# A change to a kernel

A Trainium2 kernel in raw Bass. Each change is traced through the code before it is run; then its result is given, and at the end why.

## The reference

~~~python
import numpy as np
import jax
import jax.numpy as jnp
def _softmax(x, axis=-1):
    return jax.nn.softmax(x, axis=axis)
def _gelu(x):
    return jax.nn.gelu(x, approximate=True)
def _silu(x):
    return jax.nn.silu(x)
def _sigmoid(x):
    return jax.nn.sigmoid(x)
def _layernorm(x, axis=-1, eps=1e-05):
    m = jnp.mean(x, axis=axis, keepdims=True)
    v = jnp.var(x, axis=axis, keepdims=True)
    return (x - m) / jnp.sqrt(v + eps)
def _scatter_add(tgt, idx, src, axis=0):
    return tgt.at[idx].add(src)
def _segment_sum(src, seg, n):
    return jax.ops.segment_sum(src, seg, n)
kernel_name = 'mk_gnn_preln_d2_gnn_r8_2c0e8a'
def setup_inputs(seed: int=0):
    np.random.seed(seed)
    _w = jnp.asarray
    def _rec_inputs():
        import jax
        import jax.numpy as jnp
        _gk = jax.random.key(seed)
        x = -0.0001126 + 1 * jax.random.normal(jax.random.fold_in(_gk, 1), (3750, 256), jnp.float32)
        _s = jax.random.randint(jax.random.fold_in(_gk, 2), (30000,), 0, 3750, jnp.int32)
        _d = jax.random.randint(jax.random.fold_in(_gk, 3), (30000,), 0, 3750, jnp.int32)
        _loop = jnp.arange(3750, dtype=jnp.int32)
        src = jnp.concatenate([_s, _d, _loop])
        dst = jnp.concatenate([_d, _s, _loop])
        _o = jnp.argsort(dst, stable=True)
        src = src[_o]
        dst = dst[_o]
        edge_type_8 = jax.random.randint(jax.random.fold_in(_gk, 13), (63750,), 0, 8, jnp.int32)
        return (x, src, dst, edge_type_8)
    x, src, dst, edge_type_8 = _rec_inputs()
    def _L0_gnn_setup():
        import jax, jax.numpy as jnp
        import numpy as np
        N_NODES = 3750
        N_EDGES = 60000
        IN_FEAT = 256
        OUT_FEAT = 256
        N_RELS = 8
        N_HEADS = 4
        HEAD_DIM = OUT_FEAT // N_HEADS
        LEAKY_SLOPE = 0.2
        key = jax.random.key(seed)
        ks = jax.random.split(key, 8)
        inputs = jax.random.normal(ks[0], (N_NODES, IN_FEAT), dtype=jnp.float32)
        conv_weights = jax.random.normal(ks[1], (N_RELS, N_HEADS, IN_FEAT, HEAD_DIM), dtype=jnp.float32) * (1.0 / np.sqrt(IN_FEAT))
        attn_l = jax.random.normal(ks[2], (N_RELS, N_HEADS, HEAD_DIM), dtype=jnp.float32) * 0.1
        attn_r = jax.random.normal(ks[3], (N_RELS, N_HEADS, HEAD_DIM), dtype=jnp.float32) * 0.1
        h_bias = jax.random.normal(ks[4], (OUT_FEAT,), dtype=jnp.float32) * 0.02
        edge_src = jax.random.randint(ks[5], (N_EDGES,), 0, N_NODES, dtype=jnp.int32)
        edge_dst = jax.random.randint(ks[6], (N_EDGES,), 0, N_NODES, dtype=jnp.int32)
        edge_type = jax.random.randint(ks[7], (N_EDGES,), 0, N_RELS, dtype=jnp.int32)
        return {'inputs': inputs, 'conv_weights': conv_weights, 'attn_l': attn_l, 'attn_r': attn_r, 'h_bias': h_bias, 'edge_src': edge_src, 'edge_dst': edge_dst, 'edge_type': edge_type}
    _L0_gnn_all = _L0_gnn_setup()
    _L0_gnn_in = {k: v for k, v in _L0_gnn_all.items() if k in ('conv_weights', 'attn_l', 'attn_r', 'h_bias')}
    del _L0_gnn_all
    def _L1_gnn_setup():
        import jax, jax.numpy as jnp
        import numpy as np
        N_NODES = 6250
        N_EDGES = 100000
        IN_CH = 256
        HID_CH = 256
        OUT_CH = 256
        N_LAYERS = 3
        key = jax.random.key(seed)
        ks = jax.random.split(key, 8)
        s_in = 1.0 / np.sqrt(IN_CH)
        s_h = 1.0 / np.sqrt(HID_CH)
        return {'x': jax.random.normal(ks[0], (N_NODES, IN_CH), dtype=jnp.float32), 'W_in': jax.random.normal(ks[1], (IN_CH, HID_CH), dtype=jnp.float32) * s_in, 'b_in': jnp.zeros((HID_CH,), dtype=jnp.float32), 'W_agg': jax.random.normal(ks[2], (N_LAYERS, HID_CH, HID_CH), dtype=jnp.float32) * s_h, 'W_self': jax.random.normal(ks[3], (N_LAYERS, HID_CH, HID_CH), dtype=jnp.float32) * s_h, 'b_hid': jnp.zeros((N_LAYERS, HID_CH), dtype=jnp.float32), 'W_out': jax.random.normal(ks[4], (HID_CH, OUT_CH), dtype=jnp.float32) * s_h, 'b_out': jnp.zeros((OUT_CH,), dtype=jnp.float32), 'edge_index': jax.random.randint(ks[5], (2, N_EDGES), 0, N_NODES, dtype=jnp.int64)}
    _L1_gnn_all = _L1_gnn_setup()
    _L1_gnn_in = {k: v for k, v in _L1_gnn_all.items() if k in ('W_in', 'b_in', 'W_agg', 'W_self', 'b_hid', 'W_out', 'b_out')}
    del _L1_gnn_all
    return {'x': x, 'src': src, 'dst': dst, 'edge_type_8': edge_type_8, 'L0_gnn_conv_weights': _L0_gnn_in['conv_weights'], 'L0_gnn_attn_l': _L0_gnn_in['attn_l'], 'L0_gnn_attn_r': _L0_gnn_in['attn_r'], 'L0_gnn_h_bias': _L0_gnn_in['h_bias'], 'L1_gnn_W_in': _L1_gnn_in['W_in'], 'L1_gnn_b_in': _L1_gnn_in['b_in'], 'L1_gnn_W_agg': _L1_gnn_in['W_agg'], 'L1_gnn_W_self': _L1_gnn_in['W_self'], 'L1_gnn_b_hid': _L1_gnn_in['b_hid'], 'L1_gnn_W_out': _L1_gnn_in['W_out'], 'L1_gnn_b_out': _L1_gnn_in['b_out']}
def reference(x, src, dst, edge_type_8, L0_gnn_conv_weights, L0_gnn_attn_l, L0_gnn_attn_r, L0_gnn_h_bias, L1_gnn_W_in, L1_gnn_b_in, L1_gnn_W_agg, L1_gnn_W_self, L1_gnn_b_hid, L1_gnn_W_out, L1_gnn_b_out):
    import jax
    import jax.numpy as jnp
    def _L0_gnn_ref(inputs, conv_weights, attn_l, attn_r, h_bias, edge_src, edge_dst, edge_type):
        import jax, jax.numpy as jnp
        import numpy as np
        N_NODES = 3750
        N_EDGES = 60000
        IN_FEAT = 256
        OUT_FEAT = 256
        N_RELS = 8
        N_HEADS = 4
        HEAD_DIM = OUT_FEAT // N_HEADS
        LEAKY_SLOPE = 0.2
        feat_all = jnp.einsum('ni,rhid->rnhd', inputs, conv_weights)
        feat_src_e = feat_all[edge_type, edge_src]
        feat_dst_e = feat_all[edge_type, edge_dst]
        el = jnp.sum(feat_src_e * attn_l[edge_type], axis=-1)
        er = jnp.sum(feat_dst_e * attn_r[edge_type], axis=-1)
        e = jax.nn.leaky_relu(el + er, negative_slope=LEAKY_SLOPE)
        m = jax.ops.segment_max(e, edge_dst, num_segments=N_NODES)
        ex = jnp.exp(e - m[edge_dst])
        denom = jax.ops.segment_sum(ex, edge_dst, num_segments=N_NODES)
        alpha = ex / denom[edge_dst]
        h = jax.ops.segment_sum(alpha[..., None] * feat_src_e, edge_dst, num_segments=N_NODES)
        h = h.reshape(N_NODES, OUT_FEAT) + h_bias
        return h
    def _L1_gnn_ref(x, W_in, b_in, W_agg, W_self, b_hid, W_out, b_out, edge_index):
        import jax, jax.numpy as jnp
        import numpy as np
        N_NODES = 6250
        N_EDGES = 100000
        IN_CH = 256
        HID_CH = 256
        OUT_CH = 256
        N_LAYERS = 3
        n = x.shape[0]
        dst = edge_index[0]
        src = edge_index[1]
        n_layers = W_agg.shape[0]
        h = x @ W_in + b_in
        deg = jax.ops.segment_sum(jnp.ones_like(dst, dtype=h.dtype), dst, num_segments=n)
        deg = jnp.maximum(deg, 1.0)[:, None]
        for l in range(n_layers):
            agg = jax.ops.segment_sum(h[src], dst, num_segments=n) / deg
            h = jax.nn.relu(agg @ W_agg[l] + h @ W_self[l] + b_hid[l])
        return h @ W_out + b_out
    edge_index = jnp.stack([src, dst])
    h = jnp.maximum(_layernorm(x, axis=-1), 0.0)
    x = x + _L0_gnn_ref(h, L0_gnn_conv_weights, L0_gnn_attn_l, L0_gnn_attn_r, L0_gnn_h_bias, src, dst, edge_type_8)
    h = jnp.maximum(_layernorm(x, axis=-1), 0.0)
    x = x + _L1_gnn_ref(h, L1_gnn_W_in, L1_gnn_b_in, L1_gnn_W_agg, L1_gnn_W_self, L1_gnn_b_hid, L1_gnn_W_out, L1_gnn_b_out, edge_index)
    return x
_drawn_inputs = setup_inputs
def setup_inputs(seed=0):
    import zlib
    import numpy as np
    out = dict(_drawn_inputs(seed))
    spreads = {'L1_gnn_b_in': (0.0, 0.1), 'L1_gnn_b_hid': (0.0, 0.1), 'L1_gnn_b_out': (0.0, 0.1)}
    factors = {'L0_gnn_h_bias': 3.257}
    for name, (base, spread) in spreads.items():
        noise = np.random.default_rng([zlib.crc32(name.encode()), seed]).standard_normal(out[name].shape)
        drawn = base * np.exp(spread * noise) if base else spread * noise
        out[name] = jnp.asarray(drawn.astype(out[name].dtype))
    for name, factor in factors.items():
        out[name] = (out[name] * factor).astype(out[name].dtype)
    return out
~~~

## The kernel

This version passes the check below. Parts that the changes do not touch are left out, as marked.

~~~python
import concourse.bass as bass
from concourse import mybir
from collections import namedtuple
from contextlib import ExitStack, nullcontext
FP32 = mybir.dt.float32
BF16 = mybir.dt.bfloat16
F16 = mybir.dt.float16
I16 = mybir.dt.int16
I32 = mybir.dt.int32
ALU = mybir.AluOpType
ACT = mybir.ActivationFunctionType
AX = mybir.AxisListType
P = 128
N, E, F, R, H, D = 3750, 63750, 256, 8, 4, 64
LAYERS = 3
K2 = F // P
NBLK = (N + P - 1) // P
NC = 8
CW = 4 * P
NP = NC * CW
NTAB = (NBLK + 1) * P
RH = R * H
U, G = 12, 3
QT = 4
NQT = U // QT
UH = U * H
TB = U * G
# ... lines 28 to 31 left out
CT, CR = 7, 4
T = CT * P
# ... lines 34 to 40 stand in the diff
WK, CQ = 16, 512
NQ = P // WK
NREAL = -(-N // WK)
NTW = NBLK * P // WK
W1, W2 = NREAL - 2 * SUBS, 2
BLOCK_W = [6 if b == 0 else 5 for b in range(NBLK)]
# ... lines 47 to 53 left out
ERB, CHB = 2, 3
# ... lines 55 to 57 left out
KB = 5
WLEN = 9600
Build = namedtuple("Build", "free pair evicted")
class Chain:
    def __init__(self, eng, sem, before=0):
        self.eng, self.sem, self.before, self.n = eng, sem, before, 0
    def link(self, ins):
        ins.then_inc(self.sem, 1)
        self.n += 1
        self.eng.wait_ge(self.sem, self.before + self.n)
def gnn_kernel(nc, x, src, dst, etype, conv_w, attn_l, attn_r, h_bias, w_in, b_in, w_agg, w_self,
               b_hid, w_out, b_out, out):
    ctx = ExitStack()
    with ctx:
        gat = ExitStack()
        def kept(name, shape, dt=FP32):
            return ctx.enter_context(nc.sbuf_tensor(name, shape, dt))
        def sb(name, shape, dt=FP32):
            return gat.enter_context(nc.sbuf_tensor(name, shape, dt))
        def dram(name, shape, dt=FP32):
            return nc.dram_tensor(name, shape, dt, kind="Internal").ap()
        names = {}
        phase_sems = []
        def sem(name):
            names[name] = names.get(name, 0) + 1
            s = nc.alloc_semaphore(f"{name}_{names[name]}")
            phase_sems.append(s)
            return s
        passed = nc.alloc_semaphore("passed")
        s_ga = [nc.alloc_semaphore(f"rows_gathered{g}") for g in range(G * NQT)]
        def end_phase():
            with nc.Block() as block:
                @block.gpsimd
                def _(pool):
                    for s in phase_sems:
                        pool.sem_clear(s)
            for s in phase_sems:
                nc.release_semaphore(s)
            phase_sems.clear()
        er_tab = dram("er_tab", [NTAB, RH])
        feat_tab = dram("feat_tab", [PADSRC * R + 1, FE])
        h_tab = dram("h_tab", [NP, RW])
        x1_tab = dram("x1_tab", [NP, F])
        y_tab = dram("y_tab", [NP, F])
        a_tab, res_tab = [dram(a, [ROWS * NQ, CQ], F16) for a in ("a_tab", "res_tab")]
# ... lines 103 to 112 stand in the diff
        work = sb("work", [P, WLEN])
        side = sb("side", [P, 4096])
# ... lines 115 to 121 left out
        idx_ring = sb("idx_ring", [P, TB], I32)
        io_i = sb("io_i", [P, P + 1], I32)
# ... lines 124 to 130 stand in the diff
        wlr = sb("wlr", [P, K2, 2 * RH])
        eps_c = sb("eps_c", [P, 1])
# ... lines 133 to 201 left out
        def wait_past(eng, s, count):
            if not isinstance(count, int) or count > 0:
                eng.wait_ge(s, count)
# ... lines 205 to 207 left out
        s_ld, s_xl, s_at = [nc.alloc_semaphore(a) for a in ("vectors_loaded", "all_x_loaded", "weights_in")]
# ... lines 209 to 213 left out
        key, dstm, srcr, typr = [hrow(i) for i in range(4)]
        raw = [hrow(4 + i).bitcast(I32) for i in range(4)]
        s_pad, s_rl, s_cv = sem("pads_set"), sem("rows_loaded"), sem("rows_converted")
# ... lines 217 to 277 left out
        def tile_ends(flag=None):
            s_fc, s_tp, s_br = sem("ends_picked"), sem("ends_turned"), sem("ends_rowed")
            with nc.Block() as block:
                @block.vector
                def _(dve):
                    with when(dve, flag):
                        dve.tensor_copy(first_c, key[:, :, 0]).then_inc(s_fc, 1)
                        dve.tensor_copy(last_c, key[:, :, P - 1]).then_inc(s_fc, 1)
                        dve.wait_ge(s_tp, 1)
                        for i, to in enumerate((base_r, last_r)):
                            dve.tensor_copy(to[:, 0:512], PS[0:1, 2 * i, :]).then_inc(s_br, 1)
                            dve.tensor_copy(to[:, 512:T], PS[0:1, 2 * i + 1, 0:T - 512]).then_inc(s_br, 1)
                        dve.wait_ge(s_br, 4)
                        dve.sem_inc(passed, 1)
                @block.tensor
                def _(pe):
                    with when(pe, flag):
                        pe.wait_ge(s_fc, 2)
                        for i, c1 in enumerate((first_c, last_c)):
                            for c in range(CT):
                                mm = pe.transpose(PS[0:1, 2 * i + c // 4, (c % 4) * P:(c % 4 + 1) * P],
                                                  c1[:, c:c + 1], ident[:, :])
                        mm.then_inc(s_tp, 1)
# ... lines 301 to 340 left out
        def sort_edges(flag, key_array, other_array):
# ... lines 342 to 351 left out
            s_z, s_l, s_e, s_a, s_pk, s_pp, s_pi, s_cp, s_is, s_sd, s_rl, s_rd = [sem(a) for a in (
# ... lines 353 to 356 left out
            with nc.Block() as block:
# ... lines 358 to 396 left out
                def _(dve):
                    with when(dve, flag):
# ... lines 399 to 427 left out
                        dve.sem_inc(passed, 1)
                        with dve.Fori(0, N) as v:
# ... lines 430 to 439 left out
                            dve.sem_inc(passed, 1)
# ... lines 441 to 452 left out
                        c = Chain(dve, s_rd)
                        for a, v in zip((key, dstm, srcr, typr), (N - 1, -1, PADSRC, 0)):
                            c.link(dve.memset(a[:, back_whole:CT, :], float(v)))
                        dve.wait_ge(s_rl, 16 * (back_whole + 1))
                        for i, a in enumerate((key, dstm, srcr, typr)):
                            c.link(dve.tensor_copy(a[:, 0:back_whole, :], back[:, 0:back_whole, :, i]))
                            c.link(dve.tensor_copy(a[0:back_rest, back_whole, :], back[0:back_rest, back_whole, :, i]))
        codeq, colq, quarter, fidx = hrow(4), hrow(5), hrow(6), hrow(7)
        quarter_i = hrow(8).bitcast(I32)
        scaled = stg[:, 5888:5888 + CR * P].rearrange("p (c j) -> p c j", c=CR)
        mk_all = stg[:, 6400:6400 + CR * MW].rearrange("p (c m j) -> p c m j", c=CR, m=3)
        dst16 = stg[:, 8000:8000 + CR * P // 2].bitcast(I16).rearrange("p (c j) -> p c j", c=CR)
        def tile_tables(c0, c1, flag=None):
            nc_ = c1 - c0
            cut_at = (c1 - c0) * P
            s_f, s_tt, s_te, s_mk, s_ms, s_bb = (sem("rows_made"), sem("rows_turned"), sem("tiles_made"),
                                                 sem("masks_made"), sem("masks_stored"), sem("base_spread"))
            cols = slice(c0, c1)
            cut = lambda a: a[:, cols, :]
            turned = (typr, dstm, fidx, codeq, colq)
            with nc.Block() as block:
# ... lines 474 to 531 left out
                def _(pool):
                    with when(pool, flag):
                        m = mk_all[:, 0:nc_, :, :]
                        k = scaled[:, 0:nc_, :]
                        c = Chain(pool, s_mk)
                        c.link(pool.tensor_scalar(k, cut(key), BIG, None, ALU.mult))
                        c.link(pool.memset(m[:, :, 0, 0:1], 0.0))
                        c.link(pool.tensor_tensor(m[:, :, 0, 1:P], k[:, :, 0:P - 1], k[:, :, 1:P], ALU.subtract))
# ... lines 540 to 546 stand in the diff
                        sp.wait_ge(s_mk, 6)
                        sp.dma_start(mask_tab[c0:c1, :, :].rearrange("c p n -> p c n"),
                                     mk_all[:, 0:nc_, :, :].rearrange("p c m j -> p c (m j)")).then_inc(s_ms, 16)
                        sp.dma_start(dst_tab[c0:c1, :, :].rearrange("c p j -> p c j"), dst16[:, 0:nc_, :]
                                     ).then_inc(s_ms, 16)
                        sp.wait_ge(s_ms, 32)
                        sp.sem_inc(passed, 1)
        tile_tables(0, CR)
        tile_tables(CR, CT, 0)
        s_w, s_wc, s_ws, s_ri, s_rw, s_xz = (sem("window_steps"), sem("windows_counted"), sem("window_sums"),
                                             sem("row_masks"), sem("row_masks_stored"), sem("x_zeroed"))
# ... lines 558 to 565 left out
        with nc.Block() as block:
            @block.vector
            def _(dve):
                dve.memset(x_all[:, NBLK - 1:32, :], 0.0).then_inc(s_xz, 1)
# ... lines 570 to 649 left out
            def _(sp):
# ... lines 651 to 657 left out
                sp.dma_start(bin_c[:, :], b_in.rearrange("(k p) -> p k", p=P),
                             allow_slow_non_contiguous=True).then_inc(s_ld, 16)
                sp.dma_start(bh_c[:, :, :], b_hid.rearrange("l (k p) -> p l k", p=P),
                             allow_slow_non_contiguous=True).then_inc(s_ld, 16)
# ... lines 662 to 685 left out
        s_bs, s_vr, s_sd, s_rs, s_hn, s_tp, s_ht, s_el, s_ee, s_et = [sem(x) for x in (
# ... lines 687 to 689 left out
        with nc.Block() as block:
# ... lines 691 to 770 left out
            def _(sp):
# ... lines 772 to 778 left out
                sp.wait_ge(s_et, 16 * NC)
# ... lines 780 to 784 left out
        ring = work[:, 0:TB * RW].rearrange("p (s f) -> p s f", s=TB)
# ... lines 786 to 790 left out
        hin = stg[:, 7936:7936 + 4 * RW].rearrange("p (b f) -> p b f", b=4)
        fout = stg[:, 7936:7936 + 2 * 2 * FE].rearrange("p (s r f) -> p s r f", s=2, r=2)
        b4 = lambda a: a.rearrange("p (b f) -> p b f", b=4)
        k2 = lambda a: a.rearrange("p (k n) -> p k n", k=K2)
# ... lines 795 to 801 stand in the diff
        outs = sb("outs", [P, G, RW])
        dcol = sb("dcol", [P, G])
        er_win = sb("er_win", [P, RH])
        er_sel = sb("er_sel", [P, G, UH])
# ... lines 806 to 810 left out
        cd = sb("cd", [UH, 2])
        rm = sb("rm", [1, RM])
        cs_row, cb_row, cn_row = (rm[:, 0:H * (U + 1)], rm[:, H * (U + 1):H * (2 * U + 1)], rm[:, H * (2 * U + 1):RM])
        a_row, p_row = [sb(a, [1, H * (U + 1)]) for a in ("a_row", "p_row")]
        q_row, c_row, d_row = [sb(a, [1, UH]) for a in ("q_row", "c_row", "d_row")]
# ... lines 816 to 826 stand in the diff
        (s_ix, s_gat, s_sa, s_sd, s_oh, s_db, s_ew, s_oT, s_er, s_sel, s_mk, s_c1, s_v, s_c2, s_r, s_c3, s_cd, s_c4,
         s_bk, s_ex, s_fx, s_rs, s_grp, s_ev, s_hs, s_kc, s_kp, s_dc) = [sem(a) for a in (
             "idx_ready", "quarter_summed", "quarters_scaled_act", "quarter_scaled_dve", "onehots_ready", "dst_loaded",
             "er_window_loaded", "onehotT_ready", "er_ready", "er_selected", "masks_loaded", "scores_ready",
# ... lines 831 to 841 stand in the diff
        def num(i, j, per, plus):
            return i * (G * per) + (j * per + plus)
# ... lines 844 to 849 left out
        X1_STEPS = 5
        s_xl = [sem(f"x_loaded{i}") for i in range(2)]
# ... lines 852 to 873 left out
        with nc.Block() as block:
            @block.gpsimd
            def _(pool):
                for q in range(4 * NBLK):
# ... lines 878 to 880 left out
                    pool.tensor_copy(fout[:, slot, :, F:FE],
                                     elr[:, b, 0, r * H:(r + 2) * H].rearrange("p (r h) -> p r h", r=2)).then_inc(s_el, 1)
                for slot in range(2):
                    pool.wait_ge(s_fs[slot], 16 * 2 * NBLK)
# ... lines 885 to 898 left out
                with when(pool, 2):
                    n = turns_of(pool)
                    with pool.Fori(0, n) as i:
                        for j in range(G):
                            gather(i, j)
                    for q in range(NQT):
# ... lines 905 to 911 stand in the diff
                    act.copy(idx_ring[:, q * QT:(q + 1) * QT], fidx_i[:, q * QT:(q + 1) * QT]).then_inc(s_ix, 1)
                w = 0
                for b in range(NBLK):
# ... lines 915 to 928 left out
                def weigh(i, j):
                    tiles = ring[:, j * U:(j + 1) * U, F:FE]
                    act.wait_ge(s_bk, num(i, j, 1, 1))
                    act.activation(tiles, by_head(BACK_PS).rearrange("p h t -> p t h"), ACT.Exp).then_inc(s_ex, 1)
                    act.activation(fac[:, 0:H], fac_x[:, 0:H], ACT.Exp).then_inc(s_fx, 1)
# ... lines 934 to 949 left out
                def step(i, j, last=False):
# ... lines 951 to 960 left out
                    if not last:
                        act.wait_ge(s_rs, num(i, j, 2, 2))
# ... lines 963 to 966 left out
                def turned(c):
                    act.wait_ge(s_t2, c + 1)
                    act.wait_ge(s_st, 16 * c + 16)
                    act.activation(k2(mid), BOUND, ACT.Relu).then_inc(s_ht, 1)
                def root(c):
                    act.wait_ge(s_vr, 4 * c + 4)
                    act.activation(std[:, 0, :], mv[:, 0, :, 1], ACT.Sqrt, bias=eps_c[:, :]).then_inc(s_sd2, 1)
                def rest(c):
                    act.wait_ge(s_wi, c + 1)
                    for f in range(K2):
                        act.activation(k2(h0)[:, f, :], BOUND[:, f, :], ACT.Identity, bias=bin_c[:, f:f + 1]
                                       ).then_inc(s_h0, 1)
                    for f in range(K2):
                        act.activation(hT[:, f, c * CW:(c + 1) * CW], BOUND[:, f, :], ACT.Identity,
                                       bias=bin_c[:, f:f + 1]).then_inc(s_h0, 1)
                    act.wait_ge(s_t3, c + 1)
                    act.activation(mid.rearrange("p (j n) -> p j n", j=2), BOUND, ACT.Copy).then_inc(s_tb, 1)
                def part(c):
# ... lines 985 to 987 left out
                    if c < NC:
# ... lines 989 to 991 left out
                weigh(0, 0)
# ... lines 993 to 999 stand in the diff
                        q = 4 * b + cc
# ... lines 1001 to 1023 left out
                def turn_ends(i, j):
# ... lines 1025 to 1027 left out
                    pe.transpose(F_PS, bw[:, 0:1], ident[0:UH, 0:UH]).then_inc(s_r, 1)
# ... lines 1029 to 1085 left out
                def part(c):
# ... lines 1087 to 1089 left out
                    pe.wait_ge(s_hn, 4 * d + 4)
                    pe.wait_ge(s_tb, d + 1)
# ... lines 1092 to 1094 left out
                    mm.then_inc(s_t2, 1)
                    pe.wait_ge(s_ht, d + 1)
                    pe.wait_ge(s_w, 16 * 4)
# ... lines 1098 to 1101 left out
                    mm.then_inc(s_wi, 1)
                    pe.wait_ge(s_h0, 4 * d + 4)
# ... lines 1104 to 1108 left out
                    mm.then_inc(s_t3, 1)
                pe.wait_ge(s_fe, 4 * NBLK)
# ... lines 1111 to 1114 left out
                turn_carries(0, 0).then_inc(s_cd, 1)
                turn_back(0, 0)
# ... lines 1117 to 1130 stand in the diff
                dve.sem_inc(s_gat, NQT)
                for s in (s_er, s_sel, s_ex, s_grp):
                    dve.sem_inc(s, 1)
                dve.sem_inc(s_ev, G)
                dve.sem_inc(s_in, 1)
# ... lines 1136 to 1149 left out
                def select(i, j):
# ... lines 1151 to 1159 left out
                    dve.tensor_reduce(by_head(er_sel[:, j, :]).rearrange("p h t -> p t h"),
                                      tsel[:, :, :, :].rearrange("p u r h -> p u h r"), AX.X, ALU.add).then_inc(s_sel, 1)
                CHAIN = 12
                def score(i, j):
# ... lines 1164 to 1170 left out
                    dve.scalar_tensor_tensor(sc[:, :], sc[:, :], SLOPE, sc[:, :], ALU.mult, ALU.max).then_inc(s_c1, 1)
# ... lines 1172 to 1180 left out
                def carry(i, j, first=False):
# ... lines 1182 to 1193 left out
                    c.link(dve.tensor_tensor(fac_x[:, 0:H], heads(c_row)[:, :, 0], fac_x[:, H:2 * H], ALU.subtract))
                    c.link(dve.tensor_copy(heads(a_row)[:, :, 0], heads(p_row)[:, :, U]))
                def bring(i, j):
                    dve.wait_ge(s_fx, num(i, j, 1, 1))
                    dve.wait_ge(s_grp, num(i, j, 1, 1))
# ... lines 1199 to 1205 stand in the diff
                        bring(*now)
                    c = Chain(dve, s_kc, num(i, j, CHAIN, 9))
                    c.link(dve.tensor_copy(cd[:, :], CD_PS))
# ... lines 1209 to 1252 left out
                def part(c):
                    if c == NC:
                        return
# ... lines 1256 to 1262 stand in the diff
                    heads = hin[:, :, 0:F].rearrange("p b (h d) -> p b h d", h=H)
                    k.link(dve.tensor_tensor(heads, heads, rden[:, :, 0:H].unsqueeze(3).to_broadcast([P, 4, H, D]), ALU.mult))
                    k.link(dve.tensor_tensor(b4(xc), b4(xc), hb_b[:, :].unsqueeze(1).to_broadcast([P, 4, F]), ALU.add))
                    k.link(dve.tensor_tensor(b4(xc), b4(xc), hin[:, :, 0:F], ALU.add))
                    rows = lambda b: b4(xc)[:, b, :]
                    ln_stats(dve, rows, c, 0, s_bs, s_vr)
                    wait_past(dve, s_t2, c)
                    ln_finish(dve, rows, c, 0, s_sd2, s_rs2, s_hn, hn)
                    dve.wait_ge(s_hn, 4 * c + 4)
                    dve.tensor_tensor(b4(xc), b4(xc), bout_b[:, :].unsqueeze(1).to_broadcast([P, 4, F]), ALU.add
                                      ).then_inc(s_xb, 1)
# ... lines 1274 to 1280 left out
                onehots(0, 0, 0)
                onehots(0, 0, 1)
# ... lines 1283 to 1289 stand in the diff
                             outs[:, 0:1, 0:CQ // 2].bitcast(F16).to_broadcast([P, NTW - NREAL, CQ])).then_inc(s_hz, 16)
                sp.dma_start(feat_tab[PADSRC * R:PADSRC * R + 1, :], pad_row[:, :]).then_inc(s_pr, 16)
                def load_x(c):
                    xc = b4(xb[c % 2])
                    if c == NC - 1:
# ... lines 1295 to 1304 left out
                sp.sem_inc(s_hs, 16 * G)
                sp.sem_inc(s_tb, 1)
                sp.sem_inc(s_st, 16)
# ... lines 1308 to 1311 left out
                def load_dst(i, j):
                    wait_past(sp, s_oT, num(i, j, 1, 0))
                    settle(sp, i)
                    sp.dma_start(dst_b, dst_tab.rearrange("(o c) p j -> o (c p j)", o=1)[
                        :, bass.ds(num(i, j, U * P, 0), U * P)].to_broadcast([P, U * P])).then_inc(s_db, 16)
# ... lines 1317 to 1336 left out
                def load_h(c, stores):
                    sp.wait_ge(s_hs, stores)
                    settle(sp, stores)
                    wait_past(sp, s_x1, X1_STEPS * c)
# ... lines 1341 to 1348 stand in the diff
                        sp.wait_ge(s_tb, c + 1)
                        sp.dma_start(y_rows[c - 1, :, :, :], b4(mid)).then_inc(s_st, 16)
                def reload(c):
                    if c + 2 < NC:
                        sp.wait_ge(s_sx, 16 * c + 16)
                        load_x(c + 2)
# ... lines 1355 to 1361 stand in the diff
                load_dst(0, 1)
                load_er(0, 1)
                sp.wait_ge(s_fm, 4 * NBLK)
                for to, w in ((win, w_in), (wout, w_out)):
                    sp.dma_start(to, w.rearrange("(k p) n -> p k n", p=P)).then_inc(s_w, 16)
                for to, w in ((wag, w_agg), (wse, w_self)):
                    sp.dma_start(to.rearrange("p l k n -> p (l k) n"),
                                 w.rearrange("l (k p) n -> p (l k) n", p=P)).then_inc(s_w, 16)
# ... lines 1370 to 1425 left out
        s_rt, s_as, s_rs = sem("rest_taken"), sem("counts_stored"), sem("rest_stored")
# ... lines 1427 to 1435 left out
        with nc.Block() as block:
# ... lines 1437 to 1457 left out
            def _(pe):
                with when(pe, 1):
                    with pe.Fori(0, REAL) as w:
# ... lines 1461 to 1471 left out
                        pe.sem_inc(passed, 1)
# ... lines 1473 to 1481 left out
            def _(sp):
                with when(sp, 1):
                    sp.sem_inc(s_as, 16)
                    sp.sem_inc(s_rs, 16)
                    with sp.Fori(0, REAL) as w:
# ... lines 1487 to 1489 left out
                        sp.dma_start(res_tab[bass.ds(w * P, P), :], counts[:, 1, :]).then_inc(s_rs, 16)
                    sp.wait_ge(s_as, REAL * 16 + 16)
                    sp.wait_ge(s_rs, REAL * 16 + 16)
# ... lines 1493 to 1495 left out
        cols_of = [min(CQ, N - u * CQ) for u in range(NQ)]
        blocks_of = [-(-n // P) for n in cols_of]
        PARTS = NBLK // KB
        SLOTS = 3
        y_sb = [kept(f"y_sb{i}", [P, NBLK, 3, F], BF16) for i in range(2)]
# ... lines 1501 to 1520 stand in the diff
        s_ot = [sem(f"out_stored{i}") for i in range(2)]
        with nc.Block() as block:
            @block.sync
            def _(sp):
                flag = sp.value_load(flags_i[0:1, 1:2], min_val=0, max_val=1)
                def load_y(j):
                    if j >= 2:
                        sp.wait_ge(s_y0, j - 1)
# ... lines 1529 to 1531 left out
                def load_a(ug, part):
# ... lines 1533 to 1538 stand in the diff
                load_y(0)
# ... lines 1540 to 1545 stand in the diff
                        if ug or part:
# ... lines 1547 to 1555 stand in the diff
                        sp.dma_start(rows_in[:, u % 2, 0:blocks_of[u], :],
                                     x1_tab[u * CQ:u * CQ + blocks_of[u] * P, :].rearrange("(b p) f -> p b f", p=P)
                                     ).then_inc(s_xl[u % 2], 16)
# ... lines 1559 to 1564 stand in the diff
                for j in range(PARTS):
                    act.wait_ge(s_yl[j % 2], 16 * (j // 2) + 16)
                    part = y_sb[0][:, j * KB:(j + 1) * KB, :, :]
                    act.activation(part[:, :, 0, :], rows_in[:, j % 2, :, :], ACT.Copy).then_inc(s_yh, 1)
                    act.wait_ge(s_yr, j + 1)
                    act.activation(part[:, :, 1, :], rows_in[:, j % 2, :, :], ACT.Copy).then_inc(s_ym, 1)
                for ug in range(NU):
                    l, u = divmod(ug, NQ)
                    n, nb = cols_of[u], blocks_of[u]
                    act.wait_ge(s_sum, ug + 1)
                    for f in range(K2):
                        act.activation(hT[:, f, u * CQ:u * CQ + n], mean[:, f, 0:n], ACT.Relu,
                                       bias=bh_c[:, l, f:f + 1]).then_inc(s_h, 1)
                    if l < LAYERS - 1:
                        act.wait_ge(s_rows, ug + 1)
                        to = y_sb[(l + 1) % 2][:, 4 * u:4 * u + nb, :, :]
                        act.activation(by_bank(to[:, :, 0, :]), rows_psum(nb), ACT.Copy).then_inc(s_hi, 1)
                        act.wait_ge(s_tf, ug + 1)
                        act.activation(to[:, :, 1, :], left[:, 0:nb, :], ACT.Copy).then_inc(s_mid, 1)
                    else:
                        act.wait_ge(s_tf, ug + 1)
# ... lines 1586 to 1589 left out
                        else:
                            act.dma_start(out[u * CQ:u * CQ + P, :], last[:, 0, :]).then_inc(s_ot[u % 2], 16)
                            act.dma_start(out[u * CQ + P:N, :], last[0:N - u * CQ - P, 1, :]).then_inc(s_ot[u % 2], 16)
                act.wait_ge(s_ot[0], 16 * NQ // 2)
                act.wait_ge(s_ot[1], 16 * NQ // 2 + 16)
            @block.tensor
            def _(pe):
                flag = pe.value_load(flags_i[0:1, 1:2], min_val=0, max_val=1)
                def self_sum(ug):
                    l, u = divmod(ug, NQ)
                    n = cols_of[u]
                    if ug:
                        pe.wait_ge(s_tf, ug)
# ... lines 1603 to 1606 left out
                    mm.then_inc(s_self, 1)
                def rows(ug):
                    l, u = divmod(ug, NQ)
                    weight = wout if l == LAYERS - 1 else wag[:, l + 1, :, :]
                    pe.wait_ge(s_h, K2 * ug + K2)
# ... lines 1612 to 1616 left out
                    mm.then_inc(s_rows, 1)
                def block_sum(ug, kb):
                    l, u = divmod(ug, NQ)
                    n, load = cols_of[u], ug * PARTS + kb // KB
                    if kb % KB == 0:
                        pe.wait_ge(s_al[load % SLOTS], 16 * (load // SLOTS) + 16)
                    if u == 0 and l == 0 and kb % KB == 0:
                        pe.wait_ge(s_y0, kb // KB + 1)
                    if u == 0 and l > 0 and kb % 4 == 0:
                        pe.wait_ge(s_lo, NQ * (l - 1) + kb // 4 + 1)
                    rows_of = P if kb < NBLK - 1 else TAIL
                    for f in range(K2):
                        for s in range(3):
                            mm = pe.matmul(SUMS(ug, n)[:, f, :], y_sb[l % 2][0:rows_of, kb, s, f * P:(f + 1) * P],
                                           a_sb[0:rows_of, load % SLOTS, kb % KB, 0:n], start=(kb == 0 and s == 0),
# ... lines 1632 to 1637 stand in the diff
                    with pe.If(flag > 0):
                        with pe.Fori(0, NBLK) as kb:
                            pe.wait_ge(s_rl, kb * 16 + (NBLK * ug * 16 + 16))
                            for f in range(K2):
                                for s in range(3):
                                    mm = pe.matmul(
                                        SUMS(ug, n)[:, f, :],
                                        y_sb[l % 2][:, bass.ds(kb, 1), s, f * P:(f + 1) * P].rearrange("p o n -> p (o n)"),
                                        r_sb[:, 0:n], start=False, stop=True, skip_group_check=True)
                            mm.then_inc(s_rf, 1)
# ... lines 1648 to 1659 stand in the diff
                            self_sum(ug)
# ... lines 1661 to 1666 stand in the diff
                    dve.wait_ge(s_yh, j + 1)
# ... lines 1668 to 1684 stand in the diff
                        dve.tensor_tensor(by_bank(left[:, 0:nb, :]), rows_psum(nb), by_bank(to[:, :, 0, :]), ALU.subtract
                                          ).then_inc(s_tf, 1)
                        dve.wait_ge(s_mid, ug + 1)
                        dve.tensor_tensor(to[:, :, 2, :], left[:, 0:nb, :], to[:, :, 1, :], ALU.subtract
                                          ).then_inc(s_lo, 1)
                    else:
                        dve.wait_ge(s_rows, ug + 1)
                        dve.wait_ge(s_xl[u % 2], 16 * (u // 2) + 16)
                        o = by_bank(rows_in[:, u % 2, 0:nb, :])
                        dve.tensor_tensor(o, rows_psum(nb), o, ALU.add).then_inc(s_tf, 1)
# ... lines 1695 to 1712 left out
~~~

## The check

Each version is built for the chip and then run in the instruction-level simulator with its race detector on. The run must end, and the outputs must be finite and agree with the reference within bounds. A version can fail by a data race, a semaphore race, a deadlock, NaN or inf, wrong values, a read of memory that it has not written, or a refusal by the build. The simulator fills memory that was never written with NaN and refuses most reads of bytes that still belong to an earlier tile. The race detector takes semaphore waits and drains, with what follows from them, as order. Queue order serves between TensorE's matmuls and transposes, except in the row-tile case below; on another engine it does not order a compute instruction's write after an earlier compute instruction's read, whatever the distance. It also counts as data races, when nothing orders them, two engines on one PSUM bank and 32-partition quadrant, reads included; two matmuls from different row tiles of one tiling mode into one bank and quadrant; and two Pool instructions in which different Q7 cores both read or both write the same 16 partitions, the cores being counted from each operand's start partition. A wait on an engine's compute instruction covers its earlier compute instructions. Most reads of SBUF or PSUM bytes last written under another tensor's name are refused, padding included.

## Change 1, to the kernel above

~~~diff
--- before.py
+++ after.py
@@ -34,7 +34,7 @@
 NS = T // U
 PADSRC = NBLK * P
 FE = F + H
-RW = F + H + 4
+RW = FE
 BIG = 1e30
 EPS = 1e-5
 SLOPE = 0.2
@@ -103,10 +103,10 @@
         dst_tab = dram("dst_tab", [CT, P, P], I16)
         mask_tab = dram("mask_tab", [CT, P, MW])
         rm_tab = dram("rm_tab", [NS, RM])
-        rdeg_row = dram("rdeg_row", [NP])
         hT = kept("hT", [P, K2, NP])
         wbuf = kept("wbuf", [P, 4096])
         ident = kept("ident", [P, P])
+        ones = kept("ones", [P, P])
         bh_c = kept("bh_c", [P, LAYERS, K2])
         flags_i = kept("flags_i", [1, 4], I32)
         PS = ctx.enter_context(nc.psum_tensor("PS", [P, 8, 512], FP32))
@@ -124,7 +124,6 @@
         iota_w = sb("iota_w", [P, P])
         iota_p = sb("iota_p", [P, 1])
         iota_c = sb("iota_c", [P, CQ], F16)
-        ones = sb("ones", [P, P])
         hb_b = sb("hb_b", [P, F])
         bin_c = sb("bin_c", [P, K2])
         bout_b = sb("bout_b", [P, F])
@@ -540,7 +539,7 @@
                         c.link(pool.tensor_tensor(m[:, :, 1, :], k[:, :, 0:1].to_broadcast([P, nc_, P]), k, ALU.subtract))
                         c.link(pool.tensor_tensor(m[:, :, 2, :], k, k[:, :, P - 1:P].to_broadcast([P, nc_, P]),
                                                   ALU.subtract))
-                        c.link(pool.tensor_copy(dst16[:, 0:nc_, :], cut(dstm)))
+                        c.link(pool.memset(dst16[:, 0:nc_, :], 0))
                 @block.sync
                 def _(sp):
                     with when(sp, flag):
@@ -795,7 +794,6 @@
         x1_rows = x1_tab.rearrange("(c b p) f -> c p b f", b=4, p=P)
         y_rows = y_tab.rearrange("(c b p) f -> c p b f", b=4, p=P)
         h_rows = h_tab.rearrange("(c b p) f -> c p b f", b=4, p=P)
-        deg_rows = rdeg_row.rearrange("(c b p) -> c p b", b=4, p=P)
         BOUND = PS[:, 5:7, :]
         LAST = N - (NC - 1) * CW - P
         hn = b4(hn_b)
@@ -816,11 +814,11 @@
         fac_x, fac = sb("fac_x", [1, 2 * H]), sb("fac", [1, 2 * H])
         carried = sb("carried", [1, RW])
         pad_row = sb("pad_row", [1, FE])
-        rden = sb("rden", [P, 4, H + 1])
+        rden = sb("rden", [P, 4, H])
         V_PS, A_PS, F_PS = PS[0:UH, CHB, 0:P], PS[0:1, CHB, 128:128 + UH], PS[0:1, CHB, 176:176 + UH]
-        CD_PS, BACK_PS, ROW_PS = PS[0:UH, CHB, 224:226], PS[:, CHB, 0:UH], PS[0:1, CHB, 226:226 + F + H + 1]
+        CD_PS, BACK_PS, ROW_PS = PS[0:UH, CHB, 224:226], PS[:, CHB, 0:UH], PS[0:1, CHB, 226:226 + FE]
         by_head = lambda a: a.rearrange("p (h t) -> p h t", h=H)
-        EXT = F + H + 1
+        EXT = FE
         (s_el, s_fm, s_fe, s_hz, s_in, s_pr) = [nc.alloc_semaphore(a) for a in (
             "el_placed", "feat_summed", "feat_kept", "h_zeroed", "step_buffers_set", "pad_row_stored")]
         s_fs = [nc.alloc_semaphore(f"feat_stored{i}") for i in range(2)]
@@ -831,11 +829,10 @@
              "scores_turned", "rows_scanned", "ends_rowed", "carries_ready", "carries_turned", "shifted_ready",
              "shifted_turned", "weights_ready", "carry_factor_ready", "carried_ready", "group_summed", "group_kept",
              "group_stored", "chain_links", "select_links", "row_chosen")]
-        (s_w, s_hl, s_sx, s_x1, s_xb, s_bs, s_vr, s_sd2, s_rs2, s_hn, s_t2, s_ht, s_wi, s_h0, s_t3, s_tb, s_st,
-         s_rd, s_dg) = [sem(a) for a in (
+        (s_w, s_hl, s_sx, s_x1, s_xb, s_bs, s_vr, s_sd2, s_rs2, s_hn, s_t2, s_ht, s_wi, s_h0, s_t3, s_tb, s_st) = [sem(a) for a in (
              "weights_loaded", "h_loaded", "x1_stored", "x1_steps", "x1_biased", "stats_done", "var_ready",
              "std_done", "rstd_done", "hn_ready", "hn_turned", "ht_ready", "input_layer_summed", "h0_kept",
-             "rows_summed", "rows_ready", "rows_stored", "degrees_inverted", "degrees_stored")]
+             "rows_summed", "rows_ready", "rows_stored")]
         def settle(eng, i):
             if not isinstance(i, int):
                 eng.sem_inc(passed, 1)
@@ -905,7 +902,7 @@
                         pool.sem_inc(s_ga[q], 16 * QT)
             @block.scalar
             def _(act):
-                act.wait_ge(s_in, 8)
+                act.wait_ge(s_in, 7)
                 for slot in range(2):
                     act.sem_inc(s_stored[slot], 16)
                 for q in range(G * NQT):
@@ -993,7 +990,7 @@
                 walk(act, step, part)
             @block.tensor
             def _(pe):
-                pe.wait_ge(s_in, 8)
+                pe.wait_ge(s_in, 7)
                 w = 0
                 for b in range(NBLK):
                     for cc in range(4):
@@ -1117,14 +1114,13 @@
                 walk(pe, step, part)
             @block.vector
             def _(dve):
-                dve.memset(ring[:, :, FE:RW], 1.0).then_inc(s_in, 1)
                 dve.memset(outs[:, :, :], 0.0).then_inc(s_in, 1)
                 dve.memset(pad_row[:, 0:F], 0.0).then_inc(s_in, 1)
                 dve.memset(pad_row[:, F:FE], -BIG).then_inc(s_in, 1)
                 dve.memset(a_row[:, :], -BIG).then_inc(s_in, 1)
                 dve.memset(d_row[:, :], -BIG).then_inc(s_in, 1)
                 dve.memset(fac[:, :], 1.0).then_inc(s_in, 1)
-                dve.wait_ge(s_in, 7)
+                dve.wait_ge(s_in, 6)
                 dve.sem_inc(built.free, RING)
                 dve.sem_inc(built.pair, 1)
                 dve.sem_inc(built.evicted, 2)
@@ -1199,7 +1195,7 @@
                     dve.tensor_tensor(carried[:, 0:F].rearrange("p (h d) -> p h d", h=H),
                                       ROW_PS[:, 0:F].rearrange("p (h d) -> p h d", h=H),
                                       fac[:, 0:H].unsqueeze(2).to_broadcast([1, H, D]), ALU.mult).then_inc(s_rs, 1)
-                    dve.tensor_tensor(carried[:, F:EXT], ROW_PS[:, F:EXT], fac[:, 0:H + 1], ALU.mult).then_inc(s_rs, 1)
+                    dve.tensor_tensor(carried[:, F:EXT], ROW_PS[:, F:EXT], fac[:, 0:H], ALU.mult).then_inc(s_rs, 1)
                 def shift(i, j, now=None):
                     dve.wait_ge(s_cd, num(i, j, 1, 1))
                     if now:
@@ -1256,7 +1252,6 @@
                     xc = xb[c % 2]
                     dve.wait_ge(s_xl[c % 2], 32 * (c // 2) + 32)
                     dve.wait_ge(s_hl, 16 * c + 16)
-                    wait_past(dve, s_dg, 16 * c)
                     k = Chain(dve, s_x1, X1_STEPS * c)
                     k.link(dve.tensor_scalar(rden[:, :, :], hin[:, :, F:EXT], 0.5, None, ALU.max))
                     k.link(dve.reciprocal(rden[:, :, :], rden[:, :, :]))
@@ -1283,7 +1278,7 @@
                 walk(dve, step, part)
             @block.sync
             def _(sp):
-                sp.wait_ge(s_in, 8)
+                sp.wait_ge(s_in, 7)
                 sp.dma_start(h_tab.rearrange("(b p) f -> p b f", p=P), outs[:, 0:1, :].to_broadcast([P, NP // P, RW])
                              ).then_inc(s_hz, 16)
                 sp.dma_start(a_tab[NREAL * P:NTW * P, :].rearrange("(w p) c -> p w c", p=P),
@@ -1341,8 +1336,6 @@
                     sp.dma_start(hin[:, :, :], h_rows[c, :, :, :]).then_inc(s_hl, 16)
                 def store_part(c):
                     if c < NC:
-                        sp.wait_ge(s_x1, X1_STEPS * c + 2)
-                        sp.dma_start(deg_rows[c, :, :], rden[:, :, H], allow_slow_non_contiguous=True).then_inc(s_dg, 16)
                         sp.wait_ge(s_xb, c + 1)
                         sp.dma_start(x1_rows[c, :, :, :], b4(xb[c % 2])).then_inc(s_sx, 16)
                     if c > 0:
@@ -1355,7 +1348,6 @@
                 def finished():
                     sp.wait_ge(s_sx, 16 * NC)
                     sp.wait_ge(s_st, 16 * NC + 16)
-                    sp.wait_ge(s_dg, 16 * NC)
                 load_dst(0, 0)
                 load_er(0, 0)
                 load_masks(0, 0)
@@ -1501,20 +1493,22 @@
         a_sb = kept("a_sb", [P, SLOTS, KB, CQ], F16)
         r_sb = kept("r_sb", [P, CQ], F16)
         rdeg = kept("rdeg", [P, NQ, CQ])
+        dsum, dpart = [kept(a, [P, CQ]) for a in ("dsum", "dpart")]
         TAIL = N - (NBLK - 1) * P
         rows_in = kept("rows_in", [P, 2, KB, F])
         mean = kept("mean", [P, K2, CQ])
         left = kept("left", [P, 4, F])
         SUMS = lambda ug, n: PS[:, 2 * (ug % 3):2 * (ug % 3) + 2, 0:n]
+        DEGREES = lambda ug, n: PS[:, 2 * ((ug + 2) % 3), 0:n]
         by_bank = lambda a: a.rearrange("p (j b) f -> p j b f", b=2)
         by_q = lambda tab: tab.rearrange("(r q) c -> q r c", q=NQ)
         def rows_psum(nb):
             return PS[:, 6:6 + nb // 2, :].rearrange("p j (b f) -> p j b f", b=2)
-        (s_rv, s_yh, s_yr, s_ym, s_y0, s_use, s_mean, s_self, s_sum, s_h, s_rows, s_hi, s_tf, s_mid, s_lo, s_rf, s_rl) = [
-            sem(a) for a in (
-                "inverse_degrees_loaded", "y0_high", "y0_left", "y0_mid", "y0_split", "a_used", "mean_ready",
-                "self_summed", "layer_summed", "h_ready", "rows_summed", "rows_high", "rows_taken", "rows_mid",
-                "rows_split", "rest_used", "rest_loaded")]
+        (s_dp, s_da, s_dg, s_rg, s_rv, s_yh, s_yr, s_ym, s_y0, s_use, s_mean, s_self, s_sum, s_h, s_rows, s_hi, s_tf,
+         s_mid, s_lo, s_rf, s_rl) = [sem(a) for a in (
+             "counts_reduced", "counts_added", "degrees_summed", "rest_added", "degree_steps", "y0_high", "y0_left",
+             "y0_mid", "y0_split", "a_used", "mean_ready", "self_summed", "layer_summed", "h_ready", "rows_summed",
+             "rows_high", "rows_taken", "rows_mid", "rows_split", "rest_used", "rest_loaded")]
         s_yl = [sem(f"y0_loaded{i}") for i in range(2)]
         s_al = [sem(f"a_loaded{i}") for i in range(SLOTS)]
         s_xl = [sem(f"x1_loaded{i}") for i in range(2)]
@@ -1533,6 +1527,7 @@
                     n, load = cols_of[ug % NQ], ug * PARTS + part
                     if load >= SLOTS:
                         sp.wait_ge(s_use, load - SLOTS + 1)
+                        sp.wait_ge(s_dp, min(load - SLOTS + 1, PARTS * NQ))
                     sp.dma_start(a_sb[:, load % SLOTS, :, 0:n],
                                  by_q(a_tab)[ug % NQ, part * KB * P:(part + 1) * KB * P, 0:n].rearrange(
                                      "(k p) c -> p k c", p=P)).then_inc(s_al[load % SLOTS], 16)
@@ -1540,6 +1535,7 @@
                 load_a(0, 0)
                 load_y(1)
                 sp.sem_inc(s_rf, 1)
+                sp.sem_inc(s_rg, 1)
                 for ug in range(NU):
                     n, u = cols_of[ug % NQ], ug % NQ
                     for part in range(PARTS):
@@ -1547,9 +1543,6 @@
                             load_a(ug, part)
                         if ug == 0 and part < PARTS - 2:
                             load_y(part + 2)
-                        if ug == 0 and part == PARTS - 2:
-                            sp.dma_start(rdeg[:, :, :].rearrange("p q c -> p (q c)"),
-                                         rdeg_row.rearrange("(o n) -> o n", o=1).to_broadcast([P, NP])).then_inc(s_rv, 16)
                     if ug >= NU - NQ:
                         if u >= 2:
                             sp.wait_ge(s_ot[u % 2], u // 2 * 16)
@@ -1559,6 +1552,9 @@
                     with sp.If(flag > 0):
                         with sp.Fori(0, NBLK) as kb:
                             sp.wait_ge(s_rf, kb + (NBLK * ug + 1))
+                            if ug < NQ:
+                                sp.sem_inc(passed, 1)
+                                sp.wait_ge(s_rg, kb + (NBLK * ug + 1))
                             sp.dma_start(r_sb[:, 0:n], by_q(res_tab)[u, bass.ds(kb * P, P), 0:n]).then_inc(s_rl, 16)
             @block.scalar
             def _(act):
@@ -1632,6 +1628,11 @@
                                            stop=(kb == NBLK - 1 and s == 2), skip_group_check=True)
                     if kb % KB == KB - 1:
                         mm.then_inc(s_use, 1)
+                def degrees(ug):
+                    n = cols_of[ug]
+                    pe.wait_ge(s_da, ug + 1)
+                    wait_past(pe, s_mean, ug)
+                    pe.matmul(DEGREES(ug, n), ones[:, :], dsum[:, 0:n], start=True, stop=True).then_inc(s_dg, 1)
                 def rest_sum(ug):
                     l, u = divmod(ug, NQ)
                     n = cols_of[u]
@@ -1648,12 +1649,14 @@
                 for ug in range(NU):
                     u = ug % NQ
                     short = u == NQ - 1
-                    if ug >= 3:
-                        pe.wait_ge(s_mean, ug - 2)
+                    if ug >= 2:
+                        pe.wait_ge(s_mean, ug - 1)
                     for kb in range(NBLK):
                         if kb == NBLK - 1:
                             rest_sum(ug)
                         block_sum(ug, kb)
+                        if ug < NQ and kb == NBLK - 1:
+                            degrees(ug)
                         if ug and kb == (16 if short else 7):
                             rows(ug - 1)
                         if kb == (NBLK - 2 if short else 24):
@@ -1661,6 +1664,29 @@
                 rows(NU - 1)
             @block.vector
             def _(dve):
+                flag = dve.value_load(flags_i[0:1, 1:2], min_val=0, max_val=1)
+                def count_part(ug, part):
+                    n, load = cols_of[ug], ug * PARTS + part
+                    dve.wait_ge(s_al[load % SLOTS], 16 * (load // SLOTS) + 16)
+                    if part == 0:
+                        wait_past(dve, s_dg, ug)
+                    to = dpart if part else dsum
+                    dve.tensor_reduce(to[:, 0:n], a_sb[:, load % SLOTS, :, 0:n].rearrange("p k c -> p c k"), AX.X, ALU.add
+                                      ).then_inc(s_dp, 1)
+                    dve.wait_ge(s_dp, load + 1)
+                    if part:
+                        add = dve.tensor_tensor(dsum[:, 0:n], dsum[:, 0:n], dpart[:, 0:n], ALU.add)
+                        add.then_inc(s_rv, 1)
+                        dve.wait_ge(s_rv, ug * (PARTS + 1) + part)
+                    if part == PARTS - 1:
+                        with dve.If(flag > 0):
+                            with dve.Fori(0, NBLK) as kb:
+                                dve.wait_ge(s_rl, kb * 16 + (NBLK * ug * 16 + 16))
+                                dve.sem_inc(passed, 1)
+                                dve.tensor_tensor(dsum[:, 0:n], dsum[:, 0:n], r_sb[:, 0:n], ALU.add).then_inc(s_rg, 1)
+                                dve.wait_ge(s_rg, kb + (NBLK * ug + 2))
+                                dve.sem_inc(passed, 1)
+                        dve.sem_inc(s_da, 1)
                 for j in range(PARTS):
                     part = y_sb[0][:, j * KB:(j + 1) * KB, :, :]
                     raw = rows_in[:, j % 2, :, :]
@@ -1668,17 +1694,26 @@
                     dve.tensor_tensor(raw, raw, part[:, :, 0, :], ALU.subtract).then_inc(s_yr, 1)
                     dve.wait_ge(s_ym, j + 1)
                     dve.tensor_tensor(part[:, :, 2, :], raw, part[:, :, 1, :], ALU.subtract).then_inc(s_y0, 1)
+                    count_part(0, j)
                 for ug in range(NU):
                     l, u = divmod(ug, NQ)
                     n, nb = cols_of[u], blocks_of[u]
-                    if ug == 0:
-                        dve.wait_ge(s_rv, 16)
+                    if l == 0:
+                        for part in range(1, PARTS if u else 0):
+                            count_part(ug, part)
+                        dve.wait_ge(s_dg, ug + 1)
+                        dve.tensor_scalar(rdeg[:, u, 0:n], DEGREES(ug, n), 1.0, None, ALU.max).then_inc(s_rv, 1)
+                        dve.wait_ge(s_rv, ug * (PARTS + 1) + PARTS)
+                        dve.reciprocal(rdeg[:, u, 0:n], rdeg[:, u, 0:n]).then_inc(s_rv, 1)
+                        dve.wait_ge(s_rv, ug * (PARTS + 1) + PARTS + 1)
                     dve.wait_ge(s_use, PARTS * ug + PARTS)
                     dve.tensor_tensor(mean[:, :, 0:n], SUMS(ug, n),
                                       rdeg[:, u, 0:n].unsqueeze(1).to_broadcast([P, K2, n]), ALU.mult).then_inc(s_mean, 1)
                     dve.wait_ge(s_mean, ug + 1)
                     dve.wait_ge(s_self, ug + 1)
                     dve.tensor_tensor(mean[:, :, 0:n], mean[:, :, 0:n], PS[:, 6:8, 0:n], ALU.add).then_inc(s_sum, 1)
+                    if ug + 1 < NQ:
+                        count_part(ug + 1, 0)
                     if l < LAYERS - 1:
                         to = y_sb[(l + 1) % 2][:, 4 * u:4 * u + nb, :, :]
                         dve.wait_ge(s_hi, ug + 1)
~~~

### Trace

1. The hunks, in diff order.
 - `RW = FE`: row width falls from 264 to 260 in `ring`, `outs`, `carried`, `hin` and `h_tab`.
 - `rdeg_row` goes from DRAM. `ones` moves from `sb` to `kept`.
 - `tile_tables`: the last Pool link writes `dst16` with `memset(..., 0)` in place of `tensor_copy(..., cut(dstm))`.
 - `deg_rows` goes. `rden` becomes [P, 4, H]; `ROW_PS` and `EXT` become 260 wide.
 - `s_rd` and the old `s_dg` go. The `s_in` targets become 7 and 6, and the ring memset goes.
 - `carried` uses `fac[:, 0:H]`. The `s_dg` waits and the degree store go.
 - Last phase: `dsum`, `dpart`, `DEGREES` and new semaphores are added. `load_a` waits on `s_dp`, the rest loop on `s_rg`, PE gains `degrees`, DVE gains `count_part`, and `rdeg` is computed on chip.

2. Row width. `ring` takes 36 * 260 = 9360 of `WLEN` 9600. `ROW_PS` ends at 226 + 260 = 486, inside its 512-column bank. `carried` is written over 0:256 and 256:260, its full width. `fac[:, 0:H]` against `ROW_PS[:, F:EXT]` is 4 against 4. `rden` against `hin[:, :, F:EXT]` is also 4. The a_tab zero source `outs[:, 0:1, 0:CQ // 2]` needs 256 columns and 260 exist. The shapes close.

3. `s_in`. Six memsets remain (outs, two on pad_row, a_row, d_row, fac), and `dve.wait_ge(s_in, 6)` matches them. The later `dve.sem_inc(s_in, 1)` makes 7, which act, pe and sp wait for. Does the lost ring memset leave unwritten bytes? It covered FE:RW, now empty, and a `feat_tab` row has FE columns. This closes.

4. Removed degree store. The x1 chain has max, reciprocal, multiply, add, add: five links, equal to `X1_STEPS = 5`. The only printed reader of `rden` outside DVE was the removed DMA, so the dropped `s_dg` waits go with it.

5. `dst16`. The chain links on `s_mk` are the multiply, a memset, three subtractions and the new memset: six, so `sp.wait_ge(s_mk, 6)` is met. The memset is a legal SBUF write by Pool. What does it store? `sp.dma_start(dst_tab[c0:c1, :, :]..., dst16[:, 0:nc_, :])` then stores all zeros, for columns 0..3 and, where flag 0 is set, again for 4..6. No other printed line writes `dst_tab`.

6. Is that table used? `load_dst` broadcasts `dst_tab` slices of U * P = 1536 entries into `dst_b`, on `s_db` ("dst_loaded"). Its reuse wait is `wait_past(sp, s_oT, ...)` ("onehotT_ready"), so the transposed one-hots are what consume `dst_b`. Those lead to `er_ready`, `er_sel`, and the score, the destination half of attention. The building line is left out, but its input no longer carries any edge's destination: every edge of every tile sees 0.
 For an edge whose destination is a later row of its window, the one-hot therefore picks another row's er or none. With `attn_r` scaled by 0.1 over 64 features of rectified unit-normal input, er is of order half a unit. It varies with node, relation and head. Because it varies with relation inside one destination's edges, it does not cancel in the softmax. The masks come from `key`, so segment boundaries survive and the scores stay finite. Weights shift by tens of percent, and x1 and everything after it with them.

7. The `a_sb` slots. NBLK = 30, KB = 5, PARTS = 6, NQ = 8. Load L waits for `s_use >= L - 2` and `s_dp >= min(L - 2, 48)`; the last count is number 48. A slot's next load cannot land before both PE and DVE have finished with it, so `s_al` cannot run ahead of either wait.

8. A deadlock at the start? DVE in trip j splits y part j, then counts (0, j). SP issues `load_a(0,1)` before `load_y(3)`, which needs `s_y0 >= 2`; that trip needs only load 0 counted. Load 3 needs `s_use >= 1` and `s_dp >= 1`, both from load 0. Load 5 needs 3 of each. PE reaches `degrees(0)` at kb 29, after all six loads, and `s_da` follows `count_part(0, 5)`.
 Middle trip: `count_part(1, 0)` runs after `s_sum`, before DVE waits on `s_hi`; `rows(0)` at kb 7 needs loads 6 and 7, which need `s_dp` 4 and 5. The short block u = 7 calls `rows(6)` at kb 16, in part 3, load 45, needing `s_dp >= 43`; `count_part(7, 0)` is exactly the 43rd. No cycle.

9. `s_rv`. Per ug there are five adds, the max and the reciprocal: 7 = PARTS + 1. The waits ug*7 + 1..5, ug*7 + 6 and ug*7 + 7 fit. `dpart` is rewritten only after the add reading it is waited for, and `dsum` only after `s_dg >= ug`. `s_da` follows waits on the last add, or on `s_rg` in the flagged branch.
 In that branch `s_rg` starts at 1 by SP. After kb of ug it holds 30*ug + kb + 2, which DVE waits for, and SP's wait kb + 30*ug + 1 protects `r_sb`.

10. PSUM. `DEGREES(ug)` is bank 4, 0, 2 for ug = 0, 1, 2: the first bank of `SUMS(ug - 1)`. `wait_past(pe, s_mean, ug)` puts it after the mean's read. `SUMS(ug + 2)` returns to this bank under `s_mean >= ug + 1`, and DVE reads DEGREES before that mean. Between them PE writes banks of ug + 1 and 6, 7. The Trainium skill says two engines on one bank and quadrant collide; no such overlap is found here.

11. Degree values. A sum over all rows of `a_sb` includes nodes 3750..3839. Windows 235..239 are zeroed in `a_tab`, and window 234's spare nodes have no edges. The fp32 ones matmul totals 128 partitions. The old degree counted dst and the new one counts columns of A; edges occur in both directions plus loops, so the counts agree. `ones` keeps its name and only outlives `gat`; its writer is in left-out lines.

12. Space in the last phase. The printed kept tensors come to 32768 + 16384 + 1048 + 92160 + 15360 + 1024 + 16384 + 4096 + 10240 + 8192 = 197656 bytes. That is below the roughly 208 KiB (212992 bytes) the Trainium skill gives on its SBUF page.

13. Weighing. The degree rewrite closes in semaphores, banks and values. The certain fault, on every schedule, is `pool.memset(dst16[:, 0:nc_, :], 0)`: ordering is intact and memory is written, but destinations are lost, so attention uses wrong er terms. The residual doubt is the check's width and the unseen one-hot line. The forecast is a run that ends with finite but wrong outputs.

Verdict before the run: it gives wrong values (chance of passing: 5 in 100).

### Result

The version gave wrong values.

~~~text
output 0 (3750, 256): relative error 8.366e-02 (under 2e-2 is asked for); farthest at (3639, 238): -0.37901055812835693 for -1.5238419771194458
~~~

## Trying a fix

Steps 5, 6 and 13 of the trace found it: the `memset` into `dst16` stores zeros in `dst_tab`. That fits relative error 8.366e-02 against 2e-2, and -0.379 for -1.524 at (3639, 238). A repair must supply the destinations of `dstm`, and that one link can.

~~~diff
--- before.py
+++ after.py
@@ -540,5 +540,5 @@
                         c.link(pool.tensor_tensor(m[:, :, 2, :], k, k[:, :, P - 1:P].to_broadcast([P, nc_, P]),
                                                   ALU.subtract))
-                        c.link(pool.memset(dst16[:, 0:nc_, :], 0))
+                        c.link(pool.tensor_copy(dst16[:, 0:nc_, :], cut(dstm)))
                 @block.sync
                 def _(sp):
~~~

The copy restores the line that the passing version had, on the same Pool chain: `s_mk` still reaches 6 before `sp.wait_ge(s_mk, 6)`, and no space or count changes. The narrowed rows and the degrees summed on chip stay. The risk is a second fault in the degree rewrite that the wrong values hid, for example in the left-out users of `ones` or in the late counts, yet the failing run ended without a race. Chance of passing: 93 in 100.

The patched version passed the check.

The run confirms the cause: with that one link restored the version passes, so the narrower rows and the degrees summed on chip pass along with it. The patch cures the fault, adds no order, and gives up nothing but the line at fault; no other printed line fills `dst16`. The patched version was not run on a chip, and the try guessed at no left-out line.

## Why change 1 failed

The rule comes from the code: a table must hold the values that its reader uses. Before the change, the copy from `dstm` supplied them on the `s_mk` chain that the store waits for; the change kept the link and the wait, and lost the data. A chip would lose the destinations too, since this is data and not timing; not run.

The trace in hindsight. The trace's forecast was right, by the right cause. Step 5 decided it.

One step is false. Step 12 says the "printed kept tensors come to" 197656; its 1048 covers `ident`, `ones` and `bh_c` (512 + 512 + 24) and omits `flags_i`, 16 bytes. The sum is 197672, still below about 208 KiB.

Step 6 rested on the left-out one-hot lines, and "tens of percent" was a guess; the message gives only the final error. Step 11 rested on left-out writers of `ones` and `a_tab`. The patched version keeps the degree rewrite unchanged and passes, so the doubts in steps 7 to 11 are settled for the simulator's check, on the branches that its inputs took; the messages do not show whether the `flag > 0` branch of step 9 ran.

To carry over. When a change alters what fills a table, follow the stored values to their reader: link counts and semaphores can all agree while the data is gone.
